# A change to a kernel

A Trainium2 kernel in raw Bass. Each change is traced through the code before it is run; then its result is given, and at the end why.

## The inputs

The reference program's inputs, by name, type and shape:

~~~text
x: float32 [6250, 128]
src: int32 [100000]
dst: int32 [100000]
edge_attr_16: float32 [100000, 16]
edge_type_8: int32 [100000]
edge_weight1: float32 [100000, 1]
L0_gnn_W_l: float32 [128, 128]
L0_gnn_b_l: float32 [128]
L0_gnn_W_r: float32 [128, 128]
L1_gnn_weight: float32 [8, 128, 128]
L1_gnn_bias: float32 [128]
L2_gnn_W: float32 [5, 256, 256]
L2_gnn_w_ih: float32 [768, 256]
L2_gnn_w_hh: float32 [768, 256]
L2_gnn_b_ih: float32 [768]
L2_gnn_b_hh: float32 [768]
L2_gnn_l0_w: float32 [256, 384]
L2_gnn_l0_b: float32 [256]
L2_gnn_l1_w: float32 [128, 256]
L2_gnn_l1_b: float32 [128]
L3_gnn_eW1: float32 [272, 128]
L3_gnn_eb1: float32 [128]
L3_gnn_eW2: float32 [128, 128]
L3_gnn_eb2: float32 [128]
L3_gnn_nW1: float32 [256, 128]
L3_gnn_nb1: float32 [128]
L3_gnn_nW2: float32 [128, 128]
L3_gnn_nb2: float32 [128]
~~~

## The kernel

This version passes the check below. Parts that the changes do not touch are left out, as marked.

~~~python
import math
from contextlib import ExitStack
import concourse.bass as bass
from concourse import mybir
F32 = mybir.dt.float32
I32 = mybir.dt.int32
ALU = mybir.AluOpType
ACT = mybir.ActivationFunctionType
AX = mybir.AxisListType
D = 128
LANES = 125
TILES = 50
NODES = LANES * TILES
# ... lines 14 to 18 left out
SLOT = 128
WIDE = TILES * SLOT
# ... lines 21 to 81 left out
STATE = 2 * D
# ... lines 83 to 94 left out
        self.count, self.unroll, self.before, self.after = count, unroll, before, after
# ... lines 96 to 109 left out
    def wait(self, eng, sem, i, off, per=1):
# ... lines 111 to 131 left out
        state=[dram("state0", (NODES, STATE)), dram("state1", (NODES, STATE))],
# ... lines 133 to 192 left out
    now = [x * y for x, y in zip(signs_of_level(level // 2), signs_of_level(level))]
# ... lines 194 to 222 left out
def sort_edges(nc, K, T, scattered, src, dst, edge_attr, edge_type, edge_weight):
    with ExitStack() as c:
        def sb(name, shape, dt=F32):
            return c.enter_context(nc.sbuf_tensor(name, shape, dt))
        sem = semaphores(nc, c)
        L, C = SLOT, COLS
        FIVE = 5
# ... lines 230 to 255 left out
        before = sb("before", [128, 128])
# ... lines 257 to 259 left out
        first, end, last = sb("first", [128, TILES]), sb("end", [128, TILES]), sb("last", [128, TILES])
# ... lines 261 to 291 left out
        turned = [c.enter_context(nc.psum_tensor(f"turned{q}", [128, 512], F32)) for q in range(2)]
# ... lines 293 to 529 left out
        def _(dve):
# ... lines 531 to 545 left out
            def buckets(k):
# ... lines 547 to 554 left out
                for t in range(SIGNED // FIVE):
                    for n in range(FIVE):
                        col = slice(t * FIVE + n, t * FIVE + n + 1)
# ... lines 558 to 804 left out
    return bass.RuntimeValue.of_register_unchecked(eng.to_reg(value)).with_bounds(min_val=low, max_val=high)
class Turn:
    def __init__(self, eng, rnd, i, rounds=1, visits=CHUNKS):
        self.eng, self.rnd, self.i, self.visits = eng, rnd, i, visits
        self.first = i if isinstance(i, int) else None
# ... lines 810 to 820 left out
    def has(self, b, back=0):
        return self.first is None or 0 <= 2 * self.first + b - LAG - back < TILES
    def place(self, b, back=0):
        return self.two + (b - LAG - back)
    def place_in_round(self, b, back=0):
        return 2 * self.i + (b - LAG - back)
# ... lines 827 to 846 left out
def turns(eng, rnd, body, rounds=1, tail=0, visits=CHUNKS):
# ... lines 848 to 854 left out
def numbers_of(nc, eng, kind, table, at, n, high):
    _, values = nc.values_load_multi_w_load_instructions(
        table[0:1, bass.ds(at, n)], engines=[kind], min_val=0, max_val=high,
        skip_runtime_bounds_check_because="the sort on the chip makes only numbers of the 50 tiles")
    return values
PE, DVE, ACTE, SPE = (mybir.EngineType.PE, mybir.EngineType.DVE, mybir.EngineType.Activation, mybir.EngineType.SP)
def columns_of_places(nc, eng, kind, K, turn, b, table="slot_col1", high=(TILES - 1) * SLOT):
    now, back = turn.has(b), turn.has(b, 1)
# ... lines 863 to 879 left out
def gather_rows(pool, K, S, table, width, word, rnd, gathered=GATHERED):
# ... lines 881 to 891 left out
def relay_rows(nc, sp, K, S, rnd, gathered=GATHERED, visited=CHUNKS):
    halves = -(-gathered // HALF)
    def landed(half):
        q, turn = half % (RING // HALF), RING // HALF
# ... lines 896 to 912 left out
        self.K, self.T, self.loaded, self.done = K, T, loaded, done
# ... lines 914 to 929 left out
def rows_of(nc, pe, K, turn, h, need_at=0):
# ... lines 931 to 938 left out
        last = pe.matmul(slots[k][0:LANES, 0:width], K["onehot"][:, h % ONEHOTS, k, :], rows[:, bass.ds(at[k], width)],
                         start=True, stop=True)
# ... lines 941 to 943 left out
def sum_half(nc, pe, K, S, prod, turn, h, width, scaled=None):
# ... lines 945 to 949 left out
def build_onehots(dve, K, S, q, cols, numbers=None):
# ... lines 951 to 953 left out
def build_first(dve, K, S, numbers=None):
# ... lines 955 to 965 left out
def add_half(nc, dve, K, S, prod, turn, h, added_to, numbers=None):
# ... lines 967 to 969 left out
def phase(nc, name):
    c = ExitStack()
    def sb(n, shape, dt=F32):
        return c.enter_context(nc.sbuf_tensor(f"{name}_{n}", shape, dt))
# ... lines 974 to 976 left out
    def bank(n):
        return c.enter_context(nc.psum_tensor(f"{name}_{n}", [128, 512], F32))
# ... lines 979 to 1002 left out
def layer0(nc, K, T, late, x, w_l, b_l, w_r, rel_weight):
    c, sb, sem, bank = phase(nc, "l0")
    with c:
# ... lines 1006 to 1008 left out
        xs, x1 = sb("xs", [LANES, D]), sb("x1", [LANES, D])
# ... lines 1010 to 1027 left out
        S = GatherSems(sem, "g")
        loaded, ones_set, zeroed = sem("loaded"), sem("ones_set"), sem("zeroed")
# ... lines 1030 to 1041 left out
        agg, state = K["agg"], K["state"]
        ahalves = halves_of(agg)
        FIRST = D // 2 + 1
        def sums(col, n=FIRST):
# ... lines 1046 to 1074 left out
        def _(pe):
# ... lines 1076 to 1092 left out
            def body(turn):
                if turn.first == 2:
                    count_far()
                for b in range(2):
                    now, back = columns_of_places(nc, pe, PE, K, turn, b)
# ... lines 1098 to 1127 left out
        def _(act):
            table = T["rel"].rearrange("(p t r) f -> p t (r f)", p=LANES, r=RELS)
            def body(turn):
                for b in range(2):
                    now, back = columns_of_places(nc, act, ACTE, K, turn, b)
# ... lines 1133 to 1155 left out
                            tile = numbers_of(nc, act, ACTE, K["slot_tile1"], turn.place_in_round(b, 1), 1, TILES - 1)[0]
# ... lines 1157 to 1181 left out
        def _(dve):
            def count_far():
# ... lines 1184 to 1242 left out
                dve.sem_inc(cells_ok, 1)
            def body(turn):
                if turn.first == 2:
                    count_far()
                for b in range(2):
                    now, back = columns_of_places(nc, dve, DVE, K, turn, b)
# ... lines 1249 to 1289 left out
            dve.sem_inc(S.added, CREDIT)
            dve.wait_ge(loaded, 16 * 12)
            turns(dve, 0, body)
class GatedWeights:
    def __init__(self, sb, sem, bank, K, w_ih, w_hh, b_ih, b_hh, l0_w, l1_w):
        self.K, self.biases = K, (b_ih, b_hh)
# ... lines 1296 to 1312 left out
        self.loaded, self.tr_ok, self.tr_used = sem("w_loaded"), sem("w_tr_ok"), sem("w_tr_used")
    def load(self, nc, sp):
        for (name, w, t), r in zip(self.plan, self.raw):
            sp.dma_start(r, w.rearrange("(q p) k -> p q k", p=128)).then_inc(self.loaded, 16)
        with nc.allow_non_contiguous_dma(reason="a few biases by partition"):
            for b, r in zip(self.biases, self.b_raw):
                sp.dma_start(r[:], b.rearrange("(q p) -> p q", p=128)).then_inc(self.loaded, 16)
    def transpose(self, pe):
        pe.wait_ge(self.loaded, 16 * 6)
        for n, (blocks, _) in enumerate(self.jobs):
            if n >= 2:
                pe.wait_ge(self.tr_used, n - 1)
            for j, block in enumerate(blocks):
                last = pe.transpose(self.tr[n % 2][:, j * 128:(j + 1) * 128], block, self.K["ident"][:])
            last.then_inc(self.tr_ok, 1)
# ... lines 1328 to 1331 left out
    def add_biases(self, dve):
        dve.wait_ge(self.loaded, 16 * 6)
# ... lines 1334 to 1336 left out
def layer1(nc, K, T, late, bias, w_ih, w_hh, b_ih, b_hh, l0_w, l1_w):
    c, sb, sem, bank = phase(nc, "l1")
    with c:
# ... lines 1340 to 1346 left out
        S = GatherSems(sem, "g")
        gated = GatedWeights(sb, sem, bank, K, w_ih, w_hh, b_ih, b_hh, l0_w, l1_w)
        loaded, zeros_made, zeroed, scaled = sem("loaded"), sem("zeros_made"), sem("zeroed"), sem("scaled")
# ... lines 1350 to 1352 left out
        agg, state = K["agg"], K["state"]
        def sums(col):
            return agg[0:LANES, bass.ds(col, D)]
        @block.sync
        def _(sp):
            sp.dma_start(bias_all[:], bias.rearrange("(a f) -> a f", a=1).to_broadcast([LANES, D]))\
                .then_inc(loaded, 16)
# ... lines 1360 to 1375 left out
        def _(pe):
            pe.sem_inc(S.summed, CREDIT)
# ... lines 1378 to 1391 left out
        def _(act):
            state_rows = T["state"][0].rearrange("(p t) w -> p t w", p=LANES)
            x2_rows = T["x2"].rearrange("(p t) f -> p t f", p=LANES)
# ... lines 1395 to 1400 left out
            def body(turn):
                for b in range(2):
                    now, _ = columns_of_places(nc, act, ACTE, K, turn, b)
                    for n in range(4):
                        if turn.chunks():
                            scale(turn, 4 * b + n)
                        if n == 1 and now is not None:
                            norm.deviation(act, K, turn.place(b))
                            act.copy(sums(now), K["zeros"][0:LANES, 0:D])
                            act.copy(state[:, bass.ds(now + WIDE, SLOT)], K["zeros"][:, 0:SLOT]).then_inc(cleared, 1)
                        if n == 2 and now is not None:
                            act.wait_ge(tr_ok, turn.place(b) + 1)
                            act.copy(state[:, bass.ds(now, LANES)], tr[:, 0:LANES]).then_inc(kept, 1)
                            odd = (b + 1) % 2
                            tile = numbers_of(nc, act, ACTE, K["slot_tile1"], turn.place_in_round(b), 1, TILES - 1)[0]
                            act.wait_ge(x2_ok, turn.place(b) + 1)
                            act.dma_start(x2_rows[:, bass.ds(tile, 1), :].rearrange("p t f -> p (t f)"), x2[:, odd, :])\
                                .then_inc(stored[odd], 16)
                            act.dma_start(state_rows[:, bass.ds(tile, 1), 0:D].rearrange("p t f -> p (t f)"),
                                          x2[:, odd, :]).then_inc(stored[odd], 16)
# ... lines 1421 to 1423 left out
        def _(dve):
            def body(turn):
                for b in range(2):
                    now, _ = columns_of_places(nc, dve, DVE, K, turn, b)
                    for n in range(4):
                        if turn.chunks():
                            add_half(nc, dve, K, S, prod, turn, 4 * b + n,
                                     lambda col, p: (sums(col), p[0:LANES, 0:D]), numbers)
                        if n == 0 and now is not None:
                            step = Steps(dve, sum_step, turn.place(b) * 2)
                            dve.wait_ge(S.added, turn.chunk(b * GROUP) + CREDIT)
                            step(dve.tensor_tensor(y[:], sums(now), bias_all[:], ALU.add))
                            step(dve.scalar_tensor_tensor(y[:], y[:], 0.0, state[0:LANES, bass.ds(now + WIDE, D)],
                                                          ALU.max, ALU.add))
                            norm.moments(dve, y[:], turn.place(b))
                        if n == 1 and now is not None:
                            odd = (b + 1) % 2
                            if turn.has(b, 2):
                                dve.wait_ge(stored[odd], (turn.pair + (b - 2)) * 32)
                            norm.scaled(dve, x2[:, odd, :], y[:], turn.place(b)).then_inc(x2_ok, 1)
            dve.memset(zero_rows[:], 0.0).then_inc(zeros_made, 1)
            dve.sem_inc(S.added, CREDIT)
# ... lines 1446 to 1448 left out
            dve.wait_ge(loaded, 16)
            turns(dve, 0, body)
            gated.add_biases(dve)
def layer2(nc, K, T, late, w, l0_b, l1_b, e_w1, e_b1, rounds):
    c, sb, sem, bank = phase(nc, "l2")
    with c:
        raw, wt = sb("w_raw", [128, 2, STATE]), sb("w_t", [128, 2, STATE])
        gr, gz, u, ng, dd, new = (sb(n, [128, 2, SLOT]) for n in ("gr", "gz", "u", "ng", "dd", "new"))
# ... lines 1457 to 1459 left out
        xs, xt, hid = sb("xs", [LANES, 2, D]), sb("xt", [D, SLOT]), sb("hid", [D, 2, SLOT])
        y, x3, x3t = sb("y", [LANES, D]), sb("x3", [LANES, 2, D]), sb("x3t", [D, SLOT])
# ... lines 1462 to 1466 left out
        S = GatherSems(sem, "g")
        raw_in, tr_ok, wt_ok, prod_ok, comb_ok = (
            sem(n) for n in ("w_raw_in", "w_tr_ok", "w_t_ok", "w_prod_ok", "w_comb_ok"))
        rh_ps, nz_ps = sem("rh_ps"), sem("nz_ps")
        r_ok, z_ok, u_step, u_ok, n_ok = sem("r_ok"), sem("z_ok"), sem("u_step"), sem("u_ok"), sem("n_ok")
        new_step, new_ok, kept, cleared = sem("new_step"), sem("new_ok"), sem("kept"), sem("cleared")
        rows_ps_ok, row_ok, stored = sem("rows_ps_ok"), sem("row_ok"), [sem("stored0"), sem("stored1")]
        loaded, xs_in = sem("loaded"), [sem("xs_in0"), sem("xs_in1")]
        xt_ps_ok, xt_ok, hid_ps_ok, hid_ok, y_ps_ok, y_step = (
            sem(n) for n in ("xt_ps_ok", "xt_ok", "hid_ps_ok", "hid_ok", "y_ps_ok", "y_step"))
        x3_ok, x3t_ps_ok, x3t_ok, proj_ps_ok, proj_ok = (
            sem(n) for n in ("x3_ok", "x3t_ps_ok", "x3t_ok", "proj_ps_ok", "proj_ok"))
        x3_kept, col_out = sem("x3_kept"), [sem("col_out0"), sem("col_out1")]
# ... lines 1480 to 1482 left out
        state, agg = halves_of(K["state"]), halves_of(K["agg"])
        w_comb, w_hh = K["w_comb"], K["w_hh_t"]
        r_b, h_b, n_b, z_b = (b[:, k * STATE:(k + 1) * STATE].rearrange("p (s n) -> p s n", s=2)
                              for b, k in ((rh, 0), (rh, 1), (nz, 0), (nz, 1)))
        xt_ps, x3t_ps, y_ps = (trs[:, k * SLOT:(k + 1) * SLOT] for k in range(3))
# ... lines 1488 to 1494 stand in the diff
        STORED = 16 * PAIRS
        def nodes(col):
            return bass.ds(col, LANES)
        @block.sync
        def _(sp):
            with nc.allow_non_contiguous_dma(reason="a few biases by partition"):
                sp.dma_start(b0[:], l0_b.rearrange("(q p) -> p q", p=128)).then_inc(loaded, 16)
            sp.dma_start(b1[:], l1_b.rearrange("(a f) -> a f", a=1).to_broadcast([LANES, D])).then_inc(loaded, 16)
            for k in range(2):
                sp.dma_start(w_edge[:, k, :], e_w1[k * D:(k + 1) * D, :]).then_inc(loaded, 16)
            sp.dma_start(b_edge[:], e_b1.rearrange("(a f) -> a f", a=1)).then_inc(loaded, 16)
# ... lines 1506 to 1510 left out
            for rnd in range(LAST):
# ... lines 1512 to 1515 left out
            relay_rows(nc, sp, K, S, LAST, NEAR, NEAR_VISITS)
# ... lines 1517 to 1519 left out
        def _(pool):
            for rnd in range(rounds):
                table = T["state"][rnd % 2]
                if rnd > 0:
                    for q in range(2):
                        pool.wait_ge(stored[q], rnd * STORED + 16)
                gather_rows(pool, K, S, table, STATE, 0, rnd, NEAR)
# ... lines 1527 to 1538 stand in the diff
                pe.wait_ge(S.added, rnd * NEAR_VISITS + CREDIT)
                for s in range(2):
                    for m in range(2):
                        last = pe.transpose(combined[3][:, (m * 2 + s) * 128:(m * 2 + s + 1) * 128],
                                            raw[:, s, m * 128:(m + 1) * 128], K["ident"][:])
                last.then_inc(tr_ok, 1)
                pe.wait_ge(wt_ok, rnd + 1)
                for s in range(2):
                    for h in range(2):
                        for m in range(2):
                            last = pe.matmul(combined[2 * s + h][:, 0:GATES // 2], wt[:, m, s * 128:(s + 1) * 128],
# ... lines 1550 to 1566 left out
            def dense_half(turn, b, part, rnd):
# ... lines 1568 to 1572 left out
                for j in range(STRIP_PART):
                    at = (part * STRIP_PART + j) * LANES
                    for q in range(2):
                        last = pe.matmul(slots[j][0:LANES, :], counts[:, q, at:at + LANES], sources[:, q, :],
# ... lines 1577 to 1597 stand in the diff
                def body(turn):
                    for b in range(2):
                        now, _ = columns_of_places(nc, pe, PE, K, turn, b)
# ... lines 1601 to 1614 stand in the diff
            pe.sem_inc(S.summed, CREDIT)
            pe.wait_ge(need_made, 1)
# ... lines 1617 to 1622 stand in the diff
                    odd = (b + 1) % 2
# ... lines 1624 to 1630 stand in the diff
                                pe.wait_ge(proj_ok, turn.place_in_round(b, 2))
                            for s in range(2):
                                for k in range(3):
                                    v = xt[:, 0:LANES] if k == 2 else new[:, k, 0:LANES]
# ... lines 1635 to 1647 stand in the diff
                            pe.matmul(proj_ps[0:LANES, 0, :], K["ones"][0:1, 0:LANES], b_edge[:],
# ... lines 1649 to 1670 stand in the diff
        @block.scalar
        def _(act):
            def combine(rnd):
                act.wait_ge(tr_ok, rnd + 1)
                act.copy(wt[:].rearrange("p m s -> p (m s)"), combined[3][:]).then_inc(wt_ok, 1)
                act.wait_ge(prod_ok, rnd + 1)
                for s in range(2):
                    for h in range(2):
                        last = act.copy(w_comb[:, s, h * GATES // 2:(h + 1) * GATES // 2],
                                        combined[2 * s + h][:, 0:GATES // 2])
# ... lines 1681 to 1687 stand in the diff
                    act.wait_ge(agg_ps_ok, place + 1)
                    act.copy(agg_t[:, :, 0:LANES], agg_ps[:, :, 0:LANES]).then_inc(agg_t_ok, 1)
                    act.copy(agg[0:LANES, :, bass.ds(col, SLOT)],
                             K["zeros"][0:LANES, None, :].to_broadcast([LANES, 2, SLOT])).then_inc(cleared, 1)
                if n == 1:
                    act.wait_ge(rh_ps, place + 1)
                    act.activation(gr[:, 0, 0:LANES], r_b[:, 0, 0:LANES], ACT.Sigmoid, bias=K["b_rz"][:, 0:1])
                    act.activation(gr[:, 1, 0:LANES], r_b[:, 1, 0:LANES], ACT.Sigmoid, bias=K["b_rz"][:, 1:2])\
                        .then_inc(r_ok, 1)
                if n == 2:
                    act.wait_ge(nz_ps, place + 1)
# ... lines 1699 to 1705 stand in the diff
            strips = T["dense"][0:CELLS].rearrange("(t p w) a -> p t (w a)", p=LANES, w=STRIP_WIDE)
            def load_pair(rnd, pair):
                table = T["state"][rnd % 2].rearrange("(t p) w -> p t w", p=LANES)
                if not isinstance(pair, int) or rnd * DENSE_HALVES + 2 * pair > 0:
                    act.wait_ge(dsummed, 2 * pair + rnd * DENSE_HALVES)
                act.dma_start(sources[:], table[:, bass.ds(2 * pair, 2), :]).then_inc(dloaded, 16)
                act.dma_start(counts, strips[:, bass.ds(2 * pair, 2), :]).then_inc(dloaded, 16)
            def load_next(turn, b, rnd):
                if turn.first == 0 and b == 0 or not turn.parts(b):
# ... lines 1715 to 1721 left out
            x2_rows, col_rows = (T[n].rearrange("(p t) f -> p t f", p=LANES) for n in ("x2", "xcol"))
            for rnd in range(LAST):
                into = T["state"][(rnd + 1) % 2].rearrange("(p t) w -> p t w", p=LANES)
                def body(turn):
                    for b in range(2):
                        now, back = columns_of_places(nc, act, ACTE, K, turn, b)
# ... lines 1728 to 1738 stand in the diff
                                tile = numbers_of(nc, act, ACTE, K["slot_tile1"], turn.place_in_round(b, 1), 1,
                                                  TILES - 1)[0]
# ... lines 1741 to 1748 stand in the diff
            def last_body(turn):
                for b in range(2):
                    now, back = columns_of_places(nc, act, ACTE, K, turn, b)
# ... lines 1752 to 1774 stand in the diff
                            act.wait_ge(proj_ps_ok, place + 1)
                            act.wait_ge(col_out[odd], (turn.i + (b - 3)) * 16 + 16)
                            act.copy(colrow[:, odd, :], proj_ps[0:LANES, 1, :])
                            act.copy(K["agg"][0:LANES, bass.ds(old, D)], proj_ps[0:LANES, 0, :]).then_inc(proj_ok, 1)
# ... lines 1779 to 1796 stand in the diff
        @block.vector
        def _(dve):
            def into(col, p):
                return agg[0:LANES, :, bass.ds(col, D)], p[0:LANES].rearrange("p (s n) -> p s n", s=2)
# ... lines 1801 to 1810 left out
            def dense_half(turn, b, part):
                parity = (turn.parity(4 * b + 3) + 1) % 2 if len(turn.parts(b)) == 1 else part
                cols = numbers_of(nc, dve, DVE, K["slot_col1"], FIRST_STRIP + part * STRIP_PART, STRIP_PART,
# ... lines 1814 to 1817 left out
                for j in range(STRIP_PART):
                    dve.wait_ge(dadded, number * STRIP_PART + (j + CREDIT))
                    sums, of = into(cols[j], slots_of(prod, parity)[j])
                    dve.tensor_tensor(sums, sums, of, ALU.add).then_inc(dadded, 1)
            def gate(turn, n, b, col):
                place = turn.place(b)
                if n == 1:
                    dve.wait_ge(r_ok, place + 1)
                    dve.scalar_tensor_tensor(u[:, 0, 0:LANES], h_b[:, 0, 0:LANES], K["b_n"][:, 1, 0:1],
                                             gr[:, 0, 0:LANES], ALU.add, ALU.mult)
                    dve.scalar_tensor_tensor(u[:, 1, 0:LANES], h_b[:, 1, 0:LANES], K["b_n"][:, 1, 1:2],
# ... lines 1829 to 1835 stand in the diff
                    old = state[:, :, nodes(col)]
                    step = Steps(dve, new_step, place * 2)
                    dve.wait_ge(n_ok, place + 1)
                    step(dve.tensor_tensor(dd[:, :, 0:LANES], old, ng[:, :, 0:LANES], ALU.subtract))
                    step(dve.tensor_tensor(dd[:, :, 0:LANES], dd[:, :, 0:LANES], gz[:, :, 0:LANES], ALU.mult))
                    dve.tensor_tensor(new[:, :, 0:LANES], dd[:, :, 0:LANES], ng[:, :, 0:LANES], ALU.add)\
                        .then_inc(new_ok, 1)
            def body(turn):
                for b in range(2):
                    now, _ = columns_of_places(nc, dve, DVE, K, turn, b)
                    for n in range(4):
                        if turn.chunks(4 * b + n):
                            near_half(turn, b, n, numbers)
                        if now is not None:
                            gate(turn, n, b, now)
# ... lines 1851 to 1858 left out
            dve.wait_ge(masked, 2)
            dve.tensor_single_scalar(code[:, border], code[:, border], own, ALU.subtract).then_inc(masked, 1)
            need = K["visits"][NEED_PART:NEED_PART + 1, :]
            dve.tensor_single_scalar(need[:, NEED_NEAR:NEED_NEAR + NEAR_VISITS // HALF],
# ... lines 1863 to 1868 stand in the diff
            dve.sem_inc(col_out[0], 16)
            dve.sem_inc(col_out[1], 16)
            dve.tensor_copy(numbers[:, 0:SLOT], K["iota_row"][:]).then_inc(numbered, 1)
            dve.wait_ge(numbered, 1)
            build_first(dve, K, S, numbers)
            with dve.Fori(0, LAST) as rnd:
                turns(dve, rnd, body, rounds, visits=NEAR_VISITS)
                dve.wait_ge(cleared, rnd * TILES + TILES)
            def last_body(turn):
                for b in range(2):
                    now, _ = columns_of_places(nc, dve, DVE, K, turn, b)
                    odd = (b + 1) % 2
# ... lines 1881 to 1898 stand in the diff
def edge_mlp(nc, K, T, late, row_in, e_w1, e_w2, e_b2, n_w1, n_b1, n_w2, n_b2, out):
    c, sb, sem, bank = phase(nc, "l3")
    with c:
        HALVES = CHUNKS // HALF
        W = HALF * D
# ... lines 1904 to 1912 left out
        pre1, hid, hid_t = sb("pre1", [128, W]), sb("hid", [128, 2, W]), sb("hid_t", [D, 2, HALF * SLOT])
# ... lines 1914 to 1921 left out
        loaded, zeroed = sem("loaded"), sem("zeroed")
# ... lines 1923 to 1925 left out
        hid_ps_ok, pre1_ok, hid_ok = sem("hid_ps_ok"), sem("pre1_ok"), sem("hid_ok")
# ... lines 1927 to 1929 left out
        hidn_ps_ok, hidn_ok, yn_ps_ok, y_step = sem("hidn_ps_ok"), sem("hidn_ok"), sem("yn_ps_ok"), sem("y_step")
        x4_ok, stored = sem("x4_ok"), [sem("stored0"), sem("stored1")]
        block = c.enter_context(nc.Block())
        source_rows = K["agg"][0:LANES, 0:WIDE]
        x3_rows, x3t = K["agg"][0:LANES, WIDE:2 * WIDE], K["state"][:, WIDE:2 * WIDE]
        sums = K["state"]
        line = Pipeline(HALVES, DEEP, LEAD, 4 * NODE_LAG - 1)
        number, exists, wait_half, run = line.number, line.exists, line.wait, line.run
        def place(i, off, n, back=0):
            k = off // 4 - NODE_LAG - back
            if off % 4 != n or (i is None and not 0 <= k < TILES):
                return None
            return k if i is None else i * (DEEP // 4) + k
        def node_column(eng, kind, k):
            return numbers_of(nc, eng, kind, K["slot_col2"], k, 1, (TILES - 1) * SLOT)[0]
# ... lines 1945 to 1948 left out
        def _(sp):
# ... lines 1950 to 1968 left out
            for k in range(HALF):
                sp.dma_start(w_attr[k * REC2 + 2:(k + 1) * REC2, k * D:(k + 1) * D], e_w1[2 * D:2 * D + ATTR, :])\
                    .then_inc(loaded, 16)
            sp.dma_start(K["chunk_col2"][:], T["chunk_tile2"][0:CHUNKS].rearrange("(a q) -> a q", a=1))\
                .then_inc(loaded, 16)
            sp.dma_start(w2[:], e_w2).then_inc(loaded, 16)
            sp.dma_start(b2[:], e_b2.rearrange("(a f) -> a f", a=1).to_broadcast([128, D])).then_inc(loaded, 16)
            for k in range(2):
                sp.dma_start(w1n[:, k, :], n_w1[k * D:(k + 1) * D, :]).then_inc(loaded, 16)
            sp.dma_start(w2n[:], n_w2).then_inc(loaded, 16)
            sp.dma_start(b1n[:], n_b1.rearrange("(p a) -> p a", a=1)).then_inc(loaded, 16)
            sp.dma_start(b2n[:], n_b2.rearrange("(a f) -> a f", a=1).to_broadcast([LANES, D])).then_inc(loaded, 16)
# ... lines 1981 to 2003 left out
        def _(pe):
            def step(i, off):
# ... lines 2006 to 2025 left out
                if exists(i, off - 1):
                    wait_half(pe, hid_ok, i, off - 1)
# ... lines 2028 to 2049 left out
                if k is not None:
                    col = node_column(pe, PE, k)
# ... lines 2052 to 2055 left out
                    if i is not None or k > 0:
                        pe.wait_ge(hidn_ok, k)
                        pe.wait_ge(y_step, k * 2 - 1)
# ... lines 2059 to 2062 left out
                if k is not None:
                    pe.wait_ge(hidn_ok, k + 1)
                    if i is not None or k > 0:
                        pe.wait_ge(y_step, k * 2 - 1)
                    pe.matmul(yn_ps[0:LANES, 0:D], hidn[:, 0:LANES], w2n[:], start=True, stop=True)\
                        .then_inc(yn_ps_ok, 1)
            pe.wait_ge(loaded, 192)
            run(pe, step)
        @block.scalar
        def _(act):
            def step(i, off):
# ... lines 2074 to 2083 left out
                if exists(i, off):
                    wait_half(act, pre1_ok, i, off)
                    wait_half(act, hid_t_ps_ok, i, off - 2)
                    act.activation(hid[:, off % 2, :], pre1[:], ACT.Silu).then_inc(hid_ok, 1)
# ... lines 2088 to 2102 left out
        def _(dve):
            def step(i, off):
# ... lines 2105 to 2111 left out
                if exists(i, off):
# ... lines 2113 to 2115 left out
                    wait_half(dve, hid_ok, i, off - 1)
# ... lines 2117 to 2141 left out
                if k is not None:
                    col = node_column(dve, DVE, k)
# ... lines 2144 to 2151 left out
            dve.memset(sums[:, 0:WIDE], 0.0).then_inc(zeroed, 1)
            dve.tensor_copy(numbers[:, 0:SLOT], K["iota_row"][:]).then_inc(zeroed, 1)
            dve.wait_ge(zeroed, 3)
            dve.wait_ge(loaded, 192)
            run(dve, step)
def gnn(nc, x, src, dst, edge_attr_16, edge_type_8, edge_weight1, L0_gnn_W_l, L0_gnn_b_l, L0_gnn_W_r,
# ... lines 2158 to 2160 left out
    with ExitStack() as c:
        K = {}
# ... lines 2163 to 2165 left out
        T = tables(nc, c)
# ... lines 2167 to 2170 left out
                ("slot_tile1", [1, TILES], I32), ("slot_col1", [1, TILES], I32),
                ("slot_tile2", [1, TILES], I32), ("slot_col2", [1, TILES], I32),
                ("late_rec", [128, max(LATE_LAYER0, LATE_LAYER1, LATE_ROUND, LATE_LAST), REC_LATE]))
        def sems(name, n):
            return [c.enter_context(nc.semaphore(f"{name}{r}")) for r in range(n)]
# ... lines 2176 to 2218 left out
~~~

## The check

Each version is built for the chip and then run in the instruction-level simulator with its race detector on. The run must end, and the outputs must be finite and agree with the reference within bounds. A version can fail by a data race, a semaphore race, a deadlock, NaN or inf, wrong values, a read of memory that it has not written, or a refusal by the build. The simulator fills memory that was never written with NaN and refuses most reads of bytes that still belong to an earlier tile.

## Change 1, to the kernel above

~~~diff
--- before.py
+++ after.py
@@ -1488,7 +1488,7 @@
         hid_ps, proj_ps = (rest[:, k * STATE:(k + 1) * STATE].rearrange("p (s n) -> p s n", s=2) for k in range(2))
         combined = [rh, nz, trs, prod[0]]
         numbers, numbered = rest, sem("numbered")
-        agg_row, agg_t = dd[0:LANES].rearrange("p s n -> p (s n)"), ng
+        agg_row, agg_t = wt[0:LANES, 0, :], wt[:, 1, :].rearrange("p (s n) -> p s n", s=2)
         taken, agg_ps_ok, agg_t_ok = sem("taken"), sem("agg_ps_ok"), sem("agg_t_ok")
         agg_ps = nz[:, 0:STATE].rearrange("p (s n) -> p s n", s=2)
         LAST = rounds - 1
@@ -1527,12 +1527,14 @@
                 late.scatter(pool, LATE_ROUND if rnd < LAST else LATE_LAST, 2 + rnd)
         @block.tensor
         def _(pe):
-            def product(b, gate, pairs, first=True, end=True):
+            def product(b, gate, pairs, turned=None):
                 for s in range(2):
                     out = slice(gate * STATE + s * D, gate * STATE + (s + 1) * D)
                     for n, (weight, of) in enumerate(pairs):
+                        if n == 2 and s == 0 and turned is not None:
+                            pe.wait_ge(agg_t_ok, turned)
                         last = pe.matmul(b[:, s, 0:LANES], weight[:, n % 2, out], of[n % 2],
-                                         start=first and n == 0, stop=end and n == len(pairs) - 1)
+                                         start=(n == 0), stop=(n == len(pairs) - 1))
                 return last
             def combine(rnd):
                 pe.wait_ge(raw_in, rnd * 16 + 16)
@@ -1577,21 +1579,24 @@
                                          start=(q == 0), stop=(q == 1))
                 last.then_inc(dsummed, 1)
             sums = [agg_t[:, k, 0:LANES] for k in range(2)]
-            def gates(turn, n, b, col, rnd):
+            def gates(turn, n, b, col, between=lambda: None):
                 place = turn.place(b)
                 old = [state[:, k, nodes(col)] for k in range(2)]
                 if n == 0:
+                    pe.wait_ge(u_step, place + 1)
                     product(h_b, 2, [(w_hh, old), (w_hh, old)])
                     pe.wait_ge(taken, place + 1)
+                    pe.wait_ge(u_ok, place + 1)
                     for k in range(2):
                         last = pe.transpose(agg_ps[:, k, 0:LANES], agg_row[:, k * D:(k + 1) * D],
                                             K["ident"][0:LANES, 0:LANES])
                     last.then_inc(agg_ps_ok, 1)
                 if n == 1:
-                    pe.wait_ge(agg_t_ok, place + 1)
-                    product(r_b, 0, [(w_hh, old), (w_hh, old), (w_comb, sums), (w_comb, sums)]).then_inc(rh_ps, 1)
+                    product(r_b, 0, [(w_hh, old), (w_hh, old), (w_comb, sums), (w_comb, sums)], place + 1)\
+                        .then_inc(rh_ps, 1)
                 if n == 2:
                     product(n_b, 2, [(w_comb, sums), (w_comb, sums)])
+                    between()
                     product(z_b, 1, [(w_comb, sums), (w_comb, sums), (w_hh, old), (w_hh, old)]).then_inc(nz_ps, 1)
             def round_of(rnd):
                 combine(rnd)
@@ -1601,14 +1606,14 @@
                         for n in range(4):
                             if turn.chunks(4 * b + n):
                                 near_half(turn, b, n, rnd)
-                            if n == 0 and turn.has(b, 1):
+                            if now is not None:
+                                gates(turn, n, b, now)
+                            if n == 1 and turn.has(b, 1):
                                 pe.wait_ge(new_ok, turn.place(b, 1) + 1)
                                 for s in range(2):
                                     last = pe.transpose(trs[0:LANES, s * D:(s + 1) * D], new[:, s, 0:LANES],
                                                         K["ident"][:])
                                 last.then_inc(rows_ps_ok, 1)
-                            if now is not None:
-                                gates(turn, n, b, now, rnd)
                         for part in turn.parts(b):
                             dense_half(turn, b, part, rnd)
                 turns(pe, rnd, body, rounds, visits=NEAR_VISITS)
@@ -1617,6 +1622,14 @@
             with pe.Fori(0, LAST) as rnd:
                 round_of(rnd)
             combine(LAST)
+            def output(turn, b):
+                pe.wait_ge(hid_ok, turn.place_in_round(b, 1) + 1)
+                if turn.has(b, 2):
+                    pe.wait_ge(x3t_ok, turn.place_in_round(b, 2) + 1)
+                for k in range(2):
+                    last = pe.matmul(y_ps[0:LANES, :], hid[:, k, 0:LANES], K["l1_t"][:, k, :],
+                                     start=(k == 0), stop=(k == 1))
+                last.then_inc(y_ps_ok, 1)
             def last_body(turn):
                 for b in range(2):
                     now, back = columns_of_places(nc, pe, PE, K, turn, b)
@@ -1624,7 +1637,25 @@
                     for n in range(4):
                         if turn.chunks(4 * b + n):
                             near_half(turn, b, n, LAST)
+                        if n == 2 and now is None and back is not None:
+                            output(turn, b)
+                        if now is not None:
+                            gates(turn, n, b, now, between=lambda: output(turn, b) if back is not None else None)
                         if n == 0 and back is not None:
+                            if turn.first == 2:
+                                pe.wait_ge(loaded, 16 * 5)
+                            if turn.has(b, 2):
+                                pe.wait_ge(y_step, turn.place_in_round(b, 2) * 2 + 1)
+                            pe.wait_ge(xs_in[1 - odd], (turn.i - 2) * 16 + 16)
+                            pe.transpose(xt_ps[:, 0:LANES], xs[:, 1 - odd, :], K["ident"][0:LANES, 0:LANES])\
+                                .then_inc(xt_ps_ok, 1)
+                        if n == 0 and turn.has(b, 2):
+                            if back is None:
+                                pe.wait_ge(y_step, turn.place_in_round(b, 2) * 2 + 1)
+                            pe.wait_ge(x3_ok, turn.place_in_round(b, 2) + 1)
+                            pe.transpose(x3t_ps[:, 0:LANES], x3[:, odd, :], K["ident"][0:LANES, 0:LANES])\
+                                .then_inc(x3t_ps_ok, 1)
+                        if n == 1 and back is not None:
                             pe.wait_ge(xt_ok, turn.place_in_round(b, 1) + 1)
                             pe.wait_ge(new_ok, turn.place(b, 1) + 1)
                             if turn.has(b, 3):
@@ -1635,13 +1666,7 @@
                                     last = pe.matmul(hid_ps[:, s, 0:LANES], K["l0_t"][:, k, s * 128:(s + 1) * 128], v,
                                                      start=(k == 0), stop=(k == 2))
                             last.then_inc(hid_ps_ok, 1)
-                        if n == 1 and back is not None:
-                            pe.wait_ge(hid_ok, turn.place_in_round(b, 1) + 1)
-                            for k in range(2):
-                                last = pe.matmul(y_ps[0:LANES, :], hid[:, k, 0:LANES], K["l1_t"][:, k, :],
-                                                 start=(k == 0), stop=(k == 1))
-                            last.then_inc(y_ps_ok, 1)
-                        if n == 1 and turn.has(b, 2):
+                        if n == 3 and turn.has(b, 2):
                             pe.wait_ge(x3t_ok, turn.place_in_round(b, 2) + 1)
                             v = x3t[:, 0:LANES]
                             pe.matmul(proj_ps[0:LANES, 0, :], v, w_edge[:, 0, :], start=True, stop=False)
@@ -1649,22 +1674,6 @@
                                       start=False, stop=True)
                             pe.matmul(proj_ps[0:LANES, 1, :], v, w_edge[:, 1, :], start=True, stop=True)\
                                 .then_inc(proj_ps_ok, 1)
-                        if n == 2 and now is not None:
-                            if turn.first == 1:
-                                pe.wait_ge(loaded, 16 * 5)
-                            if turn.has(b, 1):
-                                pe.wait_ge(y_step, turn.place_in_round(b, 1) * 2 + 1)
-                            pe.wait_ge(xs_in[odd], (turn.i + (b - 2)) * 16 + 16)
-                            pe.transpose(xt_ps[:, 0:LANES], xs[:, odd, :], K["ident"][0:LANES, 0:LANES])\
-                                .then_inc(xt_ps_ok, 1)
-                        if n == 3 and back is not None:
-                            pe.wait_ge(x3_ok, turn.place_in_round(b, 1) + 1)
-                            if now is not None:
-                                pe.wait_ge(xt_ok, turn.place_in_round(b) + 1)
-                            pe.transpose(x3t_ps[:, 0:LANES], x3[:, 1 - odd, :], K["ident"][0:LANES, 0:LANES])\
-                                .then_inc(x3t_ps_ok, 1)
-                        if now is not None:
-                            gates(turn, n, b, now, LAST)
                     for part in turn.parts(b):
                         dense_half(turn, b, part, LAST)
             turns(pe, LAST, last_body, rounds, tail=1, visits=NEAR_VISITS)
@@ -1681,7 +1690,7 @@
                 last.then_inc(comb_ok, 1)
             def take(turn, b, col):
                 act.wait_ge(S.added, turn.chunk(b * GROUP) + CREDIT)
-                act.copy(dd[0:LANES], agg[0:LANES, :, bass.ds(col, SLOT)]).then_inc(taken, 1)
+                act.copy(agg_row.rearrange("p (s n) -> p s n", s=2), agg[0:LANES, :, bass.ds(col, SLOT)]).then_inc(taken, 1)
             def gate(turn, n, b, col):
                 place = turn.place(b)
                 if n == 0:
@@ -1699,7 +1708,7 @@
                     act.activation(gz[:, 0, 0:LANES], z_b[:, 0, 0:LANES], ACT.Sigmoid, bias=K["b_rz"][:, 2:3])
                     act.activation(gz[:, 1, 0:LANES], z_b[:, 1, 0:LANES], ACT.Sigmoid, bias=K["b_rz"][:, 3:4])\
                         .then_inc(z_ok, 1)
-                    act.wait_ge(u_ok, place + 1)
+                    act.wait_ge(u_ok, place + 2)
                     act.activation(ng[:, 0, 0:LANES], u[:, 0, 0:LANES], ACT.Tanh, bias=K["b_n"][:, 0, 0:1])
                     act.activation(ng[:, 1, 0:LANES], u[:, 1, 0:LANES], ACT.Tanh, bias=K["b_n"][:, 0, 1:2])\
                         .then_inc(n_ok, 1)
@@ -1728,11 +1737,12 @@
                         odd = (b + 1) % 2
                         load_next(turn, b, rnd)
                         for n in range(4):
-                            if n == 0 and back is not None:
-                                act.wait_ge(rows_ps_ok, turn.place(b, 1) + 1)
                             if n == 0 and now is not None:
                                 take(turn, b, now)
-                            if n == 0 and back is not None:
+                            if now is not None:
+                                gate(turn, n, b, now)
+                            if n == 1 and back is not None:
+                                act.wait_ge(rows_ps_ok, turn.place(b, 1) + 1)
                                 act.wait_ge(stored[1 - odd], (turn.pair - 2) * 16 + 16)
                                 act.copy(row[:, 1 - odd, :], trs[0:LANES, 0:STATE]).then_inc(row_ok, 1)
                                 act.copy(state[:, :, nodes(back)], new[:, :, 0:LANES]).then_inc(kept, 1)
@@ -1741,8 +1751,6 @@
                                 act.wait_ge(row_ok, turn.place(b, 1) + 1)
                                 act.dma_start(into[:, bass.ds(tile, 1), :].rearrange("p t w -> p (t w)"),
                                               row[:, 1 - odd, :]).then_inc(stored[1 - odd], 16)
-                            if now is not None:
-                                gate(turn, n, b, now)
                 first_pair(rnd)
                 combine(rnd)
                 turns(act, rnd, body, rounds, visits=NEAR_VISITS)
@@ -1752,23 +1760,34 @@
                     odd = (b + 1) % 2
                     load_next(turn, b, LAST)
                     for n in range(4):
+                        if n == 0 and now is not None:
+                            if turn.has(b, 2):
+                                act.wait_ge(y_step, turn.place_in_round(b, 2) * 2 + 2)
+                            tile = numbers_of(nc, act, ACTE, K["slot_tile1"], turn.place_in_round(b), 1, TILES - 1)[0]
+                            act.dma_start(xs[:, odd, :], x2_rows[:, bass.ds(tile, 1), :].rearrange("p t f -> p (t f)"))\
+                                .then_inc(xs_in[odd], 16)
+                            take(turn, b, now)
+                        if now is not None:
+                            gate(turn, n, b, now)
                         if n == 0 and back is not None:
+                            act.wait_ge(xt_ps_ok, turn.place_in_round(b, 1) + 1)
+                            act.copy(xt[:, 0:LANES], xt_ps[:, 0:LANES]).then_inc(xt_ok, 1)
+                        if n == 0 and turn.has(b, 2):
+                            old = numbers_of(nc, act, ACTE, K["slot_col1"], turn.place_in_round(b, 2), 1,
+                                             (TILES - 1) * SLOT)[0]
+                            act.wait_ge(x3t_ps_ok, turn.place_in_round(b, 2) + 1)
+                            act.copy(x3t[:, 0:LANES], x3t_ps[:, 0:LANES])
+                            act.copy(K["state"][:, bass.ds(old + WIDE, LANES)], x3t_ps[:, 0:LANES]).then_inc(x3t_ok, 1)
+                            act.copy(K["agg"][0:LANES, bass.ds(old + WIDE, D)], x3[:, odd, :]).then_inc(x3_kept, 1)
+                        if n == 1 and back is not None:
                             act.wait_ge(hid_ps_ok, turn.place_in_round(b, 1) + 1)
-                        if n == 0 and now is not None:
-                            take(turn, b, now)
-                        if n == 0 and back is not None:
                             for s in range(2):
                                 last = act.activation(hid[:, s, 0:LANES], hid_ps[:, s, 0:LANES], ACT.Relu,
                                                       bias=b0[:, s:s + 1])
                             last.then_inc(hid_ok, 1)
-                        if n == 2 and now is not None:
-                            act.wait_ge(xt_ps_ok, turn.place_in_round(b) + 1)
-                            act.copy(xt[:, 0:LANES], xt_ps[:, 0:LANES]).then_inc(xt_ok, 1)
-                        if now is not None:
-                            gate(turn, n, b, now)
-                        if n == 1 and back is not None:
+                        if n == 3 and back is not None:
                             norm.deviation(act, K, turn.place_in_round(b, 1))
-                        if n == 1 and turn.has(b, 2):
+                        if n == 3 and turn.has(b, 2):
                             place = turn.place_in_round(b, 2)
                             old = numbers_of(nc, act, ACTE, K["slot_col1"], place, 1, (TILES - 1) * SLOT)[0]
                             tile = numbers_of(nc, act, ACTE, K["slot_tile1"], place, 1, TILES - 1)[0]
@@ -1779,18 +1798,6 @@
                             act.wait_ge(proj_ok, place + 1)
                             act.dma_start(col_rows[:, bass.ds(tile, 1), :].rearrange("p t f -> p (t f)"),
                                           colrow[:, odd, :]).then_inc(col_out[odd], 16)
-                        if n == 1 and turn.has(b, -1):
-                            if turn.has(b, 1):
-                                act.wait_ge(y_step, turn.place_in_round(b, 1) * 2 + 2)
-                            tile = numbers_of(nc, act, ACTE, K["slot_tile1"], turn.place_in_round(b, -1), 1,
-                                              TILES - 1)[0]
-                            act.dma_start(xs[:, 1 - odd, :], x2_rows[:, bass.ds(tile, 1), :].rearrange("p t f -> p (t f)"))\
-                                .then_inc(xs_in[1 - odd], 16)
-                        if n == 3 and back is not None:
-                            act.wait_ge(x3t_ps_ok, turn.place_in_round(b, 1) + 1)
-                            act.copy(x3t[:, 0:LANES], x3t_ps[:, 0:LANES])
-                            act.copy(K["state"][:, bass.ds(back + WIDE, LANES)], x3t_ps[:, 0:LANES]).then_inc(x3t_ok, 1)
-                            act.copy(K["agg"][0:LANES, bass.ds(back + WIDE, D)], x3[:, 1 - odd, :]).then_inc(x3_kept, 1)
             first_pair(LAST)
             combine(LAST)
             turns(act, LAST, last_body, rounds, tail=1, visits=NEAR_VISITS)
@@ -1829,7 +1836,7 @@
                                              gr[:, 1, 0:LANES], ALU.add, ALU.mult).then_inc(u_step, 1)
                 if n == 2:
                     dve.wait_ge(z_ok, place + 1)
-                    dve.wait_ge(u_step, place + 1)
+                    dve.wait_ge(u_step, place + 2)
                     dve.tensor_tensor(u[:, :, 0:LANES], u[:, :, 0:LANES], n_b[:, :, 0:LANES], ALU.add)\
                         .then_inc(u_ok, 1)
                 if n == 3:
@@ -1863,6 +1870,8 @@
                                      need[:, 0:NEAR_VISITS // HALF], float(NEAR_HALVES), ALU.min).then_inc(need_made, 1)
             dve.wait_ge(masked, 3)
             dve.sem_inc(dadded, CREDIT)
+            dve.sem_inc(u_step, 1)
+            dve.sem_inc(u_ok, 1)
             dve.sem_inc(S.added, CREDIT)
             dve.sem_inc(stored[0], 16)
             dve.sem_inc(stored[1], 16)
@@ -1881,18 +1890,18 @@
                     for n in range(4):
                         if turn.chunks(4 * b + n):
                             near_half(turn, b, n, following=False)
-                        if n == 1 and turn.has(b, 1):
+                        if n == 2 and turn.has(b, 1):
                             step = Steps(dve, y_step, turn.place_in_round(b, 1) * 2)
                             dve.wait_ge(y_ps_ok, turn.place_in_round(b, 1) + 1)
                             step(dve.tensor_tensor(y[:], y_ps[0:LANES, :], b1[:], ALU.add))
                             step(dve.scalar_tensor_tensor(y[:], y[:], 0.0, xs[:, 1 - odd, :], ALU.max, ALU.add))
                             norm.moments(dve, y[:], turn.place_in_round(b, 1))
-                        if n == 2 and turn.has(b, 1):
+                        if now is not None:
+                            gate(turn, n, b, now)
+                        if n == 3 and turn.has(b, 1):
                             if turn.has(b, 3):
                                 dve.wait_ge(x3_kept, turn.place_in_round(b, 2))
                             norm.scaled(dve, x3[:, 1 - odd, :], y[:], turn.place_in_round(b, 1)).then_inc(x3_ok, 1)
-                        if now is not None:
-                            gate(turn, n, b, now)
                     for part in turn.parts(b):
                         dense_half(turn, b, part)
             turns(dve, LAST, last_body, rounds, visits=NEAR_VISITS)
~~~

### Trace

1. The hunks in order:
- `agg_row` moves from `dd` to `wt[0:LANES, 0, :]`, and `agg_t` from `ng` to `wt[:, 1, :]`.
- `product` loses `first`/`end` and gains a mid-product wait on `agg_t_ok`.
- `gates` gains waits on `u_step` and `u_ok` and a `between` call.
- The round body moves the row transposes (bank `trs`) from n=0 to n=1.
- `output` is new (`hid`, `y_ps`).
- The last body on PE is reordered: xt and x3t at n=0, hid at n=1, y inside n=2, proj at n=3.
- On ACT, `take`, the row copy, the `xs` load, and the xt, x3t, hid, deviation and proj work move likewise.
- ACT's tanh waits `u_ok` at place+2, and DVE's add waits `u_step` at place+2. Both semaphores get a credit of 1.
- DVE's y steps move to n=2 and `norm.scaled` to n=3.

2. Shapes. `wt` is [128, 2, 256], so `agg_row` is 125 x 256 and `agg_t` is 128 x 2 x 128. The rearranged `take` output matches its 125 x 2 x 128 source. No new space is used.

3. Can `combine` overwrite live values in `wt`? ACT writes `wt` after `tr_ok`, rnd+1. PE issues those transposes after the last place's products, and the Trainium skill on TensorE says matmuls start and complete in program order, so the reads of `agg_t` and `agg_row` are finished. The other way, ACT's first `take` of a round follows its own `act.wait_ge(prod_ok, rnd + 1)`, which comes after PE's reads of `wt`. Closed.

4. Within a round, `take` for place p overwrites `agg_row` after ACT's wait `agg_ps_ok` for p-1. The `agg_t` copy waits `agg_ps_ok`, p+1, which PE issues after the n=2 products of p-1. Closed.

5. Credits. With 1 added, `pe.wait_ge(u_step, place + 1)` at place 0 is met by the credit. At place 10 it needs 11, so the adds of places 0 to 9 are done and `h_b` is free. `u_ok` at 11 means DVE's read of `n_b` for place 9 is done, and it came after `z_ok`, so ACT's read of `z_b` is done too. Bank `nz` may then take `agg_ps`. The consumers' own thresholds moved to place+2. The counts agree.

6. Do accumulation groups break? `h_b` finishes before `r_b` starts in bank `rh`, and the pause at n==2, s==0 has no other matmul inside it. In `nz`, the n group ends before `between()`, and z starts after it. `n_b` overwrites `agg_ps` only after `agg_t_ok`, waited in n=1. Closed.

7. `new`, `ng`, `gz`. DVE writes `new` for p after `n_ok`, p+1. In a round, ACT reached that after its n=1 copy of `new` to `state`, which followed `rows_ps_ok`. In the last round, `nz_ps` for p follows PE's hid matmuls of p-1. `gz` of p is written after `nz_ps`, and PE had waited `new_ok` for p-1 at n=1. `ng` follows `u_ok` of p, later on DVE than `new` of p-1. Closed.

8. `xs` numbers. The old load threshold, (i+b-2)*16+16 for place 2i+b-LAG, gives place 0 at i=1, b=1 (slot 0) if LAG is 3. The new wait at i=2, b=0 is for back 0, slot 1-odd = 0, threshold 16. At i=2, b=1 it is back 1, slot 1, 16. At i=3, b=0 it is back 2, slot 0, 32. These agree. The reload for p waits `y_step` at (p-2)*2+2, after both readers of p-2. `loaded` at `turn.first == 2` covers the first back place.

9. Deadlock in the last body? For a middle place p:
- PE n=0 needs `taken`, `y_step` of p-2 and `x3_ok` of p-2; all but `taken` come from iteration p-1.
- n=1 needs `xt_ok` from ACT n=0.
- n=2: `output` needs `hid_ok` from ACT n=1, then z. DVE n=2 takes y first, and `y_ps_ok` precedes `nz_ps`.
- ACT n=3 deviation follows DVE n=2 moments, and DVE n=3 `scaled` follows that.
- PE n=3 proj needs `x3t_ok` from ACT n=0.

At p=50, output runs through the `now is None` branch. At p=51, x3t of 49 and proj run. No cycle shows.

10. Bank `rest`. hid of p-1 waits `proj_ok`, p-2, so ACT's proj reads up to p-3 are done. proj of p-2 at n=3 comes after `output` waited `hid_ok`, p, so ACT has left `hid_ps`. Ordered.

11. Bank `trs` holds `xt_ps`, `x3t_ps` and `y_ps` at columns 0, 128 and 256. The Trainium skill on PSUM says two engines may not touch one bank and quadrant at once, even at disjoint columns. Iteration p in PE order:
- xt of p-1: `y_step` at (p-2)*2+1 orders DVE's read of `y_ps`. x3t of p-3 was copied before the `output` of iteration p-1, which waited `x3t_ok`.
- Directly after it comes x3t of p-2, behind `pe.wait_ge(x3_ok, turn.place_in_round(b, 2) + 1)`.
- `output` waits `x3t_ok`, p-1, and hid had waited `xt_ok`.

12. Is ACT's `act.copy(xt[:, 0:LANES], xt_ps[:, 0:LANES])` ordered with the x3t transpose? ACT may start it at `xt_ps_ok` = p. PE at that moment needs only `x3_ok` = p-1. That comes from DVE's n=3 `norm.scaled` in iteration p-1, which does not depend on xt of p-1. The first `xt_ok` wait for p is in the n=1 hid block, after the transpose. The removed block had `pe.wait_ge(xt_ok, turn.place_in_round(b) + 1)` before exactly this transpose, and nothing replaces it.

13. First trip with numbers: p=2, i=2, b=1. PE transposes xs of place 1 and raises `xt_ps_ok` to 2. ACT may read `trs` columns 0:125. PE waits `x3_ok` >= 1 and writes `trs` columns 128:253. Both span quadrants 0 to 3. If `x3_ok` arrives while ACT copies, they overlap. ACT has `agg_t` and clear copies ahead, so some schedules miss it, but no semaphore orders the pair.

14. Does surrounding code respect whole banks? DVE waits `z_ok` before adding `n_b`, though it reads no `gz`, and `output` waits `x3t_ok` only for bank sharing. The omission is thus inconsistent with the rest.

15. Remaining: `x3` slot reuse waits `x3_kept`, p-2, covering p-3. `x3t` is rewritten after `x3t_ps_ok`, later on PE than proj of p-3. `hid` likewise. All hold.

16. The one fault found is step 12: a PE write and an ACT read of bank `trs` that nothing orders. It is possible on every steady trip of the last round rather than certain in time. Values and counts otherwise hold, so the forecast is a data race of the bank-conflict kind.

Verdict before the run: it fails with a data race (chance of passing: 30 in 100).

### Result

The version failed with a data race.

~~~text
PsumBankConflict: PSUM bank conflict (core 0): Activation READ(l2_trs) and the earlier PE WRITE(l2_trs) both use PSUM bank 6, partitions 0-31, and nothing orders them: the earlier instruction is PE instruction #12468 and engine Activation is only synchronized with PE instructions through #12467.
Prior Instruction I-53262 :  PE Matmult wait:S[l2_x3_ok]>=1 out=[dt.float32@l2_trs_set+128:[[512, 128], [1, 125]]] in=[dt.float32@ident_set:[[128, 125], [1, 125]], dt.float32@l2_x3_set:[[256, 125], [1, 128]]] start_tensor_calc=True stop_tensor_calc=True is_transpose=True tile_size=(128, 128) tile_position=(0, 0)  update:S[l2_x3t_ps_ok]++1
Current Instruction I-57843 : ACT TensorCopy wait:S[l2_xt_ps_ok]>=2 out=[dt.float32@l2_xt_set:[[128, 128], [1, 125]]] in=[dt.float32@l2_trs_set:[[512, 128], [1, 125]]]  update:S[l2_xt_ok]++1
~~~

## Trying a fix

Step 12 already names this pair. PE #12468 is the x3t transpose behind `l2_x3_ok` >= 1, writing `l2_trs` from column 128. ACT's xt copy waits only `l2_xt_ps_ok` >= 2, and its ordering stops at PE #12467. The `xt_ok` wait removed from before that transpose can return, counted for the back place.

~~~diff
--- before.py
+++ after.py
@@ -1653,4 +1653,6 @@
                             if back is None:
                                 pe.wait_ge(y_step, turn.place_in_round(b, 2) * 2 + 1)
+                            else:
+                                pe.wait_ge(xt_ok, turn.place_in_round(b, 1) + 1)
                             pe.wait_ge(x3_ok, turn.place_in_round(b, 2) + 1)
                             pe.transpose(x3t_ps[:, 0:LANES], x3[:, odd, :], K["ident"][0:LANES, 0:LANES])\
~~~

PE now starts the x3t transpose only after ACT's xt copy has ended. ACT can reach that copy: its n=0 gate needs `agg_ps_ok`, which PE raises earlier, and `xt_ps_ok` is raised just before the wait. The drain trip without a back place keeps its `y_step` wait, and its last xt copy was ordered by the hid block. No space or count changes. The remaining risk is a second conflict in the reordered last round, hidden by this early one. Chance of passing: 85 in 100.

The patched version passed the check.

The pass confirms that the restored order removes the reported conflict and that no second fault shows in the check; the patched version was not run on a chip. The patch cures the fault. It gives up the overlap of the `x3t_ps` transpose with ACT's xt copy: PE now also waits out the `agg_t` and clear copies ahead of that copy. The reordering of change 1 stays.

## Why change 1 failed

The rule that decides is the one on the Trainium skill's PSUM page: two engines on one bank and quadrant must be ordered, even at disjoint columns. Before the change, `pe.wait_ge(xt_ok, turn.place_in_round(b) + 1)` stood before the `x3t_ps` transpose, so ACT had left the bank. A chip would be harmed when the two overlap: that page gives PSUM_COLLISION and mostly wrong data for the colliding read.

The trace in hindsight. The forecast of a data race was right, and steps 12 and 13 decided it: the first gives the missing order, the second the trip on which it was reported.

Step 8 took LAG as 3 from a left-out line, only as an "if"; the thresholds in the message count places, so they do not test it. The pass of the patched version supports the closings of steps 3 to 10 and 15 (buffers in `wt`, the two credits, `xs` counts, no cycle, bank `rest`), because that version keeps those lines. No second fault was named.

To carry over. When a matmul or transpose is moved next to another that fills a different slice of the same PSUM bank on the same quadrants, check that each access of the first slice by another engine is ordered against the second write; a removed wait on the reader's semaphore may have protected the bank, not only the data.
